# DLRM forward pass: embedding lookups, pairwise dot products, three-layer perceptron

A Trainium2 kernel in raw Bass, and a series of changes to it. Each change is traced through the code, then its result is given.

The kernel runs a batch of 512 rows, the width of `turn_ps[:, 0, :]`, as four tiles of 128, each in two units of 64. Six small "hot" tables are looked up by one-hot matmuls: the scalar engine rounds a table into `table_hi`, the vector engine puts the remainder into `table_lo`, both engines share the writing of the `one_hot` ring, and the tensor engine accumulates the products in `hot_bank(n)`. The other twenty tables are fetched by indirect DMAs on the gpsimd queue into `rows`, in groups of four, four and two per unit, then transposed into `turn_ps` and placed in `features_t`. Gram matmuls form the pair products, which are copied into `pairs` and feed three dense layers. Every order between engines and DMAs comes from explicit semaphores such as `rows_in`, `turned`, `hi_made`, `lo_made`, `one_hot_used` and `whole_made`.

## The inputs

The reference program's inputs, by name, type and shape:

~~~text
r_dense_features: float32 [512, 128]
ids: int32 [512, 26]
tbl_0: float32 [1250, 128]
tbl_1: float32 [1000, 128]
tbl_2: float32 [1250, 128]
tbl_3: float32 [1250, 128]
tbl_4: float32 [12500, 128]
tbl_5: float32 [1250, 128]
tbl_6: float32 [125000, 128]
tbl_7: float32 [1000, 128]
tbl_8: float32 [12500, 128]
tbl_9: float32 [1250, 128]
tbl_10: float32 [1250, 128]
tbl_11: float32 [1250, 128]
tbl_12: float32 [12500, 128]
tbl_13: float32 [1000, 128]
tbl_14: float32 [12500, 128]
tbl_15: float32 [12500, 128]
tbl_16: float32 [1000, 128]
tbl_17: float32 [12500, 128]
tbl_18: float32 [1250, 128]
tbl_19: float32 [1000, 128]
tbl_20: float32 [1250, 128]
tbl_21: float32 [1000, 128]
tbl_22: float32 [12500, 128]
tbl_23: float32 [1000, 128]
tbl_24: float32 [1250, 128]
tbl_25: float32 [1000, 128]
W_top1: float32 [607, 512]
b_top1: float32 [512]
W_top2: float32 [512, 256]
b_top2: float32 [256]
W_top3: float32 [256, 1]
~~~

## The kernel

This version passes the check below.

~~~python
from contextlib import ExitStack
import numpy as np
import concourse.bass as bass
from concourse import mybir
F32 = mybir.dt.float32
F32R = mybir.dt.float32r
I32 = mybir.dt.int32
ALU = mybir.AluOpType
ACT = mybir.ActivationFunctionType
TABLES = 26
FEATURES = TABLES + 1
SLOTS = 32
COLUMNS = 14
PAIR_PARTS = 4
HOT = (1, 7, 13, 16, 19, 21)
GATHERED = tuple(i for i in range(TABLES) if i not in HOT)
GATHERS = len(GATHERED) // 2
GROUPS = tuple(range(min(4, GATHERS - n)) for n in range(0, GATHERS, 4))
EARLY = (2, 4)
FEATURE_OF = (0, *(1 + i for i in HOT), *(1 + i for i in GATHERED))
def pair_places():
    for k in range(4):
        for g in range(SLOTS):
            for i in range(PAIR_PARTS):
                c = 4 * i + k
                if g >= FEATURES or c >= COLUMNS:
                    yield 32 * k + g, i, None, False
                elif c + 1 <= g <= c + 13:
                    yield 32 * k + g, i, (c, g), False
                elif c + 14 < FEATURES and g != c + 14:
                    yield 32 * k + g, i, (min(g, c + 14), max(g, c + 14)), True
                else:
                    yield 32 * k + g, i, None, False
def dlrm_program(nc, ids, table_starts, gathered_tables, hot_ids, hot_tables, dense, w_dense, w_pairs, w2, columns,
                 late_rows, y):
    batch, dim = dense.shape
    P = 128
    tiles, units, unit = batch // P, 2, 64
    hidden1, hidden2 = w_pairs.shape[2], w2.shape[1]
    n1, n2 = hidden1 // P, hidden2 // P
    quads = 8
    halves = unit // 4 // quads
    n_hot = len(HOT)
    hot_rows = [next(r for r in range(P, 0, -1) if table.shape[0] % r == 0) for table in hot_tables]
    hot_parts = [table.shape[0] // r for table, r in zip(hot_tables, hot_rows)]
    max_parts = max(hot_parts)
    n_groups = len(GROUPS)
    ring = 6
    hot_list = [(n, c) for n in range(n_hot) for c in range(hot_parts[n])]
    act_share = [i for i, (n, c) in enumerate(hot_list) if c % 4 == 3]
    assert halves == 2 and n_groups == 3 and hidden1 == 512 and 1 + n_hot + 2 * GATHERS == FEATURES
    with ExitStack() as ctx:
        def sbuf(name, shape, dt=F32):
            return ctx.enter_context(nc.sbuf_tensor(name, shape, dt))
        def psum(name, shape):
            return ctx.enter_context(nc.psum_tensor(name, shape, F32))
        def sem(name):
            return ctx.enter_context(nc.semaphore(name))
        ids_sb = sbuf("ids_sb", [P, tiles * units, GATHERS], I32)
        starts_sb = sbuf("starts_sb", [P, GATHERS], I32)
        row_at = sbuf("row_at", [P, tiles * units, GATHERS], I32)
        rows = sbuf("rows", [P, tiles * units, GATHERS, dim])
        dense_rows = sbuf("dense_rows", [P, tiles, dim])
        whole_t = sbuf("whole_t", [P, 1 + n_hot, batch])
        features_t = sbuf("features_t", [P, P, SLOTS])
        pairs = sbuf("pairs", [P, PAIR_PARTS, P])
        late_sb = sbuf("late_sb", [P, PAIR_PARTS], I32)
        w_pairs_sb = sbuf("w_pairs_sb", [P, PAIR_PARTS, hidden1])
        w_dense_sb = sbuf("w_dense_sb", [P, 2, hidden1])
        w_dense_sum = sbuf("w_dense_sum", [P, hidden1])
        w2_sb = sbuf("w2_sb", [P, n1, hidden2])
        columns_sb = sbuf("columns_sb", [P, n1 + n2 + n2])
        b1_sb, b2_sb, w3_sb = columns_sb[:, 0:n1], columns_sb[:, n1:n1 + n2], columns_sb[:, n1 + n2:n1 + 2 * n2]
        hidden1_t = sbuf("hidden1_t", [P, n1, P])
        hidden2_t = sbuf("hidden2_t", [P, n2, P])
        y_row = sbuf("y_row", [1, batch])
        ident = sbuf("ident", [P, P])
        row_ids = sbuf("row_ids", [P, n_hot, max_parts])
        hot_ids_sb = sbuf("hot_ids_sb", [P, n_hot, batch], I32)
        table_sb = sbuf("table_sb", [P, n_hot, max_parts * dim])
        table_hi = sbuf("table_hi", [P, 2, max_parts * dim], F32R)
        table_lo = sbuf("table_lo", [P, 2, max_parts * dim], F32R)
        distance = sbuf("distance", [P, batch])
        one_hot = sbuf("one_hot", [P, ring, batch], F32R)
        turn_ps = psum("turn_ps", [P, 3, 512])
        gram_ps = psum("gram_ps", [P, 2, quads, P])
        dense_ps = psum("dense_ps", [P, 512])
        ids_in, dense_in, rows_found = sem("ids_in"), sem("dense_in"), sem("rows_found")
        hot_in = [sem(f"hot_in{n}") for n in range(n_hot)]
        weights_in = sem("weights_in")
        w_dense_summed, start_zeroed = sem("w_dense_summed"), sem("start_zeroed")
        ident_zeroed, ident_made, row_ids_made = sem("ident_zeroed"), sem("ident_made"), sem("row_ids_made")
        hi_made, lo_made, distance_made = sem("hi_made"), sem("lo_made"), sem("distance_made")
        one_hot_dve, one_hot_act = sem("one_hot_dve"), sem("one_hot_act")
        one_hot_used, whole_made, dense_turned = sem("one_hot_used"), sem("whole_made"), sem("dense_turned")
        rows_in = [[sem(f"rows_in{at}_{n}") for n in range(n_groups)] for at in range(tiles * units)]
        turned = [[sem(f"turned{u}{n}") for n in range(n_groups)] for u in range(units)]
        placed_act, placed_dve, whole_placed = sem("placed_act"), sem("placed_dve"), sem("whole_placed")
        gram_done, pairs_plain, pairs_whole = sem("gram_done"), sem("pairs_plain"), sem("pairs_whole")
        layer1_done, layer1_out = sem("layer1_done"), sem("layer1_out")
        layer2_done, layer2_out = sem("layer2_done"), sem("layer2_out")
        layer3_done, y_out, y_stored = sem("layer3_done"), sem("y_out"), sem("y_stored")
        n_weight_loads = 5
        act_groups, dve_groups = range(0, n_groups, 2), range(1, n_groups, 2)
        slots = features_t[:, :, :].rearrange("p b s -> p s b")
        def wait_placed(engine, t, u, n):
            if n in act_groups:
                engine.wait_ge(placed_act, (t * units + u) * len(act_groups) + n // 2 + 1)
            else:
                engine.wait_ge(placed_dve, (t * units + u) * len(dve_groups) + n // 2 + 1)
        def place(copy, u, n):
            slot = 1 + n_hot + 8 * n
            count = 2 * len(GROUPS[n])
            src = turn_ps[:, n, 0:count * unit].rearrange("p (s b) -> p s b", b=unit)
            return copy(slots[:, slot:slot + count, u * unit:(u + 1) * unit], src)
        def pair_block(u, half, j, k, first, count):
            at = FEATURES * j + first + k
            src = gram_ps[32 * j:32 * j + 32, half, :, at:at + 4 * (count - 1) + 1:4].rearrange("p q i -> p i q")
            b = u * unit + half * quads * 4 + j
            return pairs[32 * k:32 * k + 32, 0:count, b:b + 4 * (quads - 1) + 1:4], src
        def hot_bank(n):
            return gram_ps[:, n % 2, 0:4, :].rearrange("p q c -> p (q c)")
        layer1_at = [dense_ps[:, m * P:(m + 1) * P] for m in range(n1)]
        layer2_at = [dense_ps[:, m * P:(m + 1) * P] for m in range(n2)]
        layer3_at = dense_ps[0:1, n2 * P:(n2 + 1) * P]
        last_layer1_at = [layer1_at[0], layer1_at[1], turn_ps[:, 0, 0:P], turn_ps[:, 0, P:2 * P]]
        last_layer2_at = [turn_ps[:, 1 + m, 0:P] for m in range(n2)]
        last_layer3_at = gram_ps[0:1, 0, 0, :]
        y_line = y.rearrange("(o b) c -> o (b c)", o=1)
        with nc.Block() as block:
            @block.sync
            def _(sp):
                sp.dma_start(ids_sb[:, :, :], ids).then_inc(ids_in, 16)
                sp.dma_start(starts_sb[:, :], table_starts).then_inc(ids_in, 16)
                for n, table in enumerate(hot_tables):
                    sp.dma_start(hot_ids_sb[:, n, :], hot_ids[n:n + 1, :].broadcast_to([P, batch])).then_inc(hot_in[n], 16)
                    if n > 0:
                        sp.dma_start(table_sb[0:hot_rows[n], n, 0:hot_parts[n] * dim],
                                     table.rearrange("(p c) d -> p (c d)", c=hot_parts[n])).then_inc(hot_in[n], 16)
                sp.dma_start(late_sb[:, :], late_rows).then_inc(weights_in, 16)
                sp.dma_start(w_dense_sb[:, :, :], w_dense.rearrange("c p n -> p c n")).then_inc(weights_in, 16)
                sp.dma_start(w_pairs_sb[:, :, :], w_pairs).then_inc(weights_in, 16)
                sp.dma_start(w2_sb[:, :, :], w2.rearrange("(c p) n -> p c n", p=P)).then_inc(weights_in, 16)
                with sp.Fori(0, tiles) as t:
                    sp.wait_ge(y_out, t + 1)
                    sp.dma_start(y_line[:, bass.ds(t * P, P)], y_row[0:1, bass.ds(t * P, P)]).then_inc(y_stored, 16)
                sp.wait_ge(y_stored, 16 * tiles)
            @block.gpsimd
            def _(pool):
                nc.gpsimd.memset(ident[:, :], 0.0).then_inc(ident_zeroed, 1)
                for n in range(n_hot):
                    nc.gpsimd.iota(row_ids[:, n, 0:hot_parts[n]], pattern=[[1, hot_parts[n]]], base=0,
                                   channel_multiplier=hot_parts[n], allow_small_or_imprecise_dtypes=True).then_inc(row_ids_made, 1)
                pool.wait_ge(ident_zeroed, 1)
                nc.gpsimd.affine_select(out=ident[:, :], in_=ident[:, :], compare_op=ALU.not_equal, fill=1.0,
                                        base=0, pattern=[[-1, P]], channel_multiplier=1).then_inc(ident_made, 1)
                pool.wait_ge(rows_found, 1)
                for t in range(tiles):
                    for u in range(units):
                        for n, group in enumerate(GROUPS):
                            for m in group:
                                at = t * units + u
                                pool.indirect_dma_start(rows[:, at, 4 * n + m, :], None, gathered_tables,
                                                        bass.IndirectOffsetOnAxis(ap=row_at[:, at, 4 * n + m:4 * n + m + 1], axis=0)
                                                        ).then_inc(rows_in[at][n], 16)
            @block.scalar
            def _(act):
                act.dma_start(table_sb[0:hot_rows[0], 0, 0:hot_parts[0] * dim],
                              hot_tables[0].rearrange("(p c) d -> p (c d)", c=hot_parts[0])).then_inc(hot_in[0], 16)
                act.dma_start(dense_rows[:, :, :], dense.rearrange("(t p) d -> p t d", p=P)).then_inc(dense_in, 16)
                act.dma_start(columns_sb[:, :], columns).then_inc(weights_in, 16)
                def place_groups(t, u):
                    if t >= 1:
                        act.wait_ge(gram_done, ((t - 1) * units + u + 1) * halves)
                    for n in act_groups:
                        act.wait_ge(turned[u][n], t + 1)
                        place(act.copy, u, n).then_inc(placed_act, 1)
                def one_hot_part(i):
                    n, c = hot_list[i]
                    r = hot_rows[n]
                    if i >= ring:
                        act.wait_ge(one_hot_used, i - ring + 1)
                    if act_share.index(i) >= 1:
                        act.wait_ge(one_hot_act, act_share.index(i))
                    nc.scalar.activation(distance[0:r, :], hot_ids_sb[0:r, n, :], ACT.Abs, scale=-1.0,
                                         bias=row_ids[0:r, n, c:c + 1]).then_inc(distance_made, 1)
                    act.wait_ge(distance_made, act_share.index(i) + 1)
                    nc.scalar.activation(one_hot[0:r, i % ring, :], distance[0:r, :], ACT.Relu, scale=-1.0,
                                         bias=1.0).then_inc(one_hot_act, 1)
                act.wait_ge(row_ids_made, n_hot)
                for n in range(n_hot):
                    act.wait_ge(hot_in[n], 32)
                    if n >= 2:
                        act.wait_ge(one_hot_used, sum(hot_parts[:n - 1]))
                    r, c = hot_rows[n], hot_parts[n] * dim
                    nc.scalar.activation(table_hi[0:r, n % 2, 0:c], table_sb[0:r, n, 0:c], ACT.Copy).then_inc(hi_made, 1)
                    if n == 0:
                        act.wait_ge(dense_turned, 1)
                        nc.scalar.activation(whole_t[:, 0, :], turn_ps[:, 0, :], ACT.Copy).then_inc(whole_made, 1)
                    if n >= 2:
                        nc.scalar.activation(whole_t[:, n - 1, :], hot_bank(n - 2), ACT.Copy).then_inc(whole_made, 1)
                    if n - 1 in EARLY:
                        act.wait_ge(start_zeroed, 2)
                        place_groups(0, EARLY.index(n - 1))
                    for i in act_share:
                        if hot_list[i][0] == n:
                            one_hot_part(i)
                for n in range(n_hot - 2, n_hot):
                    act.wait_ge(one_hot_used, sum(hot_parts[:n + 1]))
                    nc.scalar.activation(whole_t[:, n + 1, :], hot_bank(n), ACT.Copy).then_inc(whole_made, 1)
                act.wait_ge(weights_in, 16 * n_weight_loads)
                def plain_pairs(t, u):
                    for half in range(halves):
                        act.wait_ge(gram_done, (t * units + u) * halves + half + 1)
                        for j in range(4):
                            for k in range(4):
                                last = act.copy(*pair_block(u, half, j, k, 0, len(range(k, COLUMNS, 4))))
                            last.then_inc(pairs_plain, 1)
                def layer1_relu(t, at, one_bank):
                    for m in range(n1):
                        if one_bank and m == 0:
                            act.wait_ge(layer1_done, 2 * t + 2)
                        if not one_bank and m % 2 == 0:
                            act.wait_ge(layer1_done, 2 * t + m // 2 + 1)
                        nc.scalar.activation(hidden1_t[:, m, :], at[m], ACT.Relu, bias=b1_sb[:, m:m + 1]).then_inc(layer1_out, 1)
                def layer2_relu(t, at):
                    act.wait_ge(layer2_done, t + 1)
                    for m in range(n2):
                        nc.scalar.activation(hidden2_t[:, m, :], at[m], ACT.Relu, bias=b2_sb[:, m:m + 1]).then_inc(layer2_out, 1)
                def results(t, at, own):
                    act.wait_ge(layer3_done, t + 1)
                    nc.scalar.activation(y_row[0:1, own], at, ACT.Copy).then_inc(y_out, 1)
                for t in range(tiles):
                    last = t == tiles - 1
                    plain_pairs(t, 0)
                    if t >= 1:
                        if last:
                            layer2_relu(t - 1, layer2_at)
                        place_groups(t, 1)
                        if not last:
                            layer2_relu(t - 1, layer2_at)
                    plain_pairs(t, 1)
                    if not last:
                        place_groups(t + 1, 0)
                    if t >= 1:
                        results(t - 1, layer3_at, slice((t - 1) * P, t * P))
                    layer1_relu(t, last_layer1_at if last else layer1_at, one_bank=not last)
                layer2_relu(tiles - 1, last_layer2_at)
                results(tiles - 1, last_layer3_at, slice(batch - P, batch))
            @block.vector
            def _(dve):
                nc.vector.memset(features_t[:, :, FEATURES:SLOTS], 0.0).then_inc(start_zeroed, 1)
                nc.vector.memset(pairs[:, PAIR_PARTS - 1, :], 0.0).then_inc(start_zeroed, 1)
                dve.wait_ge(ids_in, 32)
                starts = starts_sb[:, :].rearrange("p (o g) -> p o g", o=1).broadcast_to([P, tiles * units, GATHERS])
                nc.vector.tensor_tensor(row_at[:, :, :], ids_sb[:, :, :], starts, ALU.add).then_inc(rows_found, 1)
                dve.wait_ge(row_ids_made, n_hot)
                def place_whole(t, u):
                    b = t * P + u * unit
                    nc.vector.tensor_copy(slots[:, 0:1 + n_hot, u * unit:(u + 1) * unit],
                                          whole_t[:, :, b:b + unit]).then_inc(whole_placed, 1)
                def place_groups(t, u):
                    if t >= 1:
                        dve.wait_ge(gram_done, ((t - 1) * units + u + 1) * halves)
                        place_whole(t, u)
                    for n in dve_groups:
                        dve.wait_ge(turned[u][n], t + 1)
                        place(nc.vector.tensor_copy, u, n).then_inc(placed_dve, 1)
                def low_part(n):
                    r, c = hot_rows[n], hot_parts[n] * dim
                    dve.wait_ge(hi_made, n + 1)
                    nc.vector.tensor_tensor(table_lo[0:r, n % 2, 0:c], table_sb[0:r, n, 0:c],
                                            table_hi[0:r, n % 2, 0:c].bitcast(F32), ALU.subtract).then_inc(lo_made, 1)
                low_part(0)
                for i, (n, c) in enumerate(hot_list):
                    r = hot_rows[n]
                    if c == 0:
                        dve.wait_ge(hot_in[n], 32)
                    if i not in act_share:
                        if i >= ring:
                            dve.wait_ge(one_hot_used, i - ring + 1)
                        nc.vector.tensor_scalar(one_hot[0:r, i % ring, :], hot_ids_sb[0:r, n, :], row_ids[0:r, n, c:c + 1],
                                                None, ALU.is_equal).then_inc(one_hot_dve, 1)
                    if c == hot_parts[n] // 2 + 1 and n + 1 < n_hot:
                        low_part(n + 1)
                    if c == 2 and n - 1 in EARLY:
                        dve.wait_ge(start_zeroed, 2)
                        place_groups(0, EARLY.index(n - 1))
                dve.wait_ge(weights_in, 16 * n_weight_loads)
                nc.vector.tensor_tensor(w_dense_sum[:, :], w_dense_sb[:, 0, :], w_dense_sb[:, 1, :], ALU.add).then_inc(w_dense_summed, 1)
                dve.wait_ge(whole_made, 1 + n_hot)
                def late_pairs(t, u):
                    for half in range(halves):
                        for j in range(4):
                            dve.wait_ge(pairs_plain, ((t * units + u) * halves + half) * 4 + j + 1)
                            for k in range(4):
                                count = len(range(k, FEATURES - COLUMNS, 4))
                                dst, src = pair_block(u, half, j, k, COLUMNS, count)
                                late = late_sb[32 * k:32 * k + 32, 0:count].rearrange("p (i o) -> p i o", o=1)
                                last = nc.vector.copy_predicated(dst, late.broadcast_to([32, count, quads]), src)
                        last.then_inc(pairs_whole, 1)
                place_whole(0, 0)
                place_whole(0, 1)
                for t in range(tiles):
                    late_pairs(t, 0)
                    if t >= 1:
                        place_groups(t, 1)
                    late_pairs(t, 1)
                    if t + 1 < tiles:
                        place_groups(t + 1, 0)
            @block.tensor
            def _(pe):
                def transpose_groups(t, u):
                    for n, group in enumerate(GROUPS):
                        pe.wait_ge(rows_in[t * units + u][n], 16 * len(group))
                        for m in group:
                            last = nc.tensor.transpose(turn_ps[:, n, m * P:(m + 1) * P], rows[:, t * units + u, 4 * n + m, :], ident[:, :])
                        last.then_inc(turned[u][n], 1)
                def products(t, u, first=False):
                    pe.wait_ge(whole_placed, t * units + u + 1)
                    for n in range(n_groups):
                        wait_placed(pe, t, u, n)
                    for half in range(halves):
                        if not first:
                            pe.wait_ge(pairs_whole, (t * units + u - 1) * halves + half + 1)
                        for q in range(quads):
                            b = u * unit + (half * quads + q) * 4
                            last = nc.tensor.matmul(gram_ps[:, half, q, 0:4 * FEATURES], features_t[:, b:b + 4, :],
                                                    features_t[:, b:b + 4, 0:FEATURES], start=True, stop=True)
                        last.then_inc(gram_done, 1)
                def layer1(t, at):
                    pe.wait_ge(pairs_whole, (t + 1) * units * halves)
                    for m in range(n1):
                        nc.tensor.matmul(at[m], w_dense_sum[:, m * P:(m + 1) * P], whole_t[:, 0, t * P:(t + 1) * P], start=True, stop=False)
                        for i in range(PAIR_PARTS):
                            last = nc.tensor.matmul(at[m], w_pairs_sb[:, i, m * P:(m + 1) * P], pairs[:, i, :],
                                                    start=False, stop=(i == PAIR_PARTS - 1))
                        if m % 2 == 1:
                            last.then_inc(layer1_done, 1)
                def layer2(t):
                    pe.wait_ge(layer1_out, (t + 1) * n1)
                    for m in range(n2):
                        for i in range(n1):
                            last = nc.tensor.matmul(layer2_at[m], w2_sb[:, i, m * P:(m + 1) * P],
                                                    hidden1_t[:, i, :], start=(i == 0), stop=(i == n1 - 1))
                    last.then_inc(layer2_done, 1)
                def layer3(t, at):
                    pe.wait_ge(layer2_out, (t + 1) * n2)
                    for i in range(n2):
                        last = nc.tensor.matmul(at, w3_sb[:, i:i + 1], hidden2_t[:, i, :], start=(i == 0), stop=(i == n2 - 1))
                    last.then_inc(layer3_done, 1)
                pe.wait_ge(ident_made, 1)
                pe.wait_ge(dense_in, 16)
                for t in range(tiles):
                    last = nc.tensor.transpose(turn_ps[:, 0, t * P:(t + 1) * P], dense_rows[:, t, :], ident[:, :])
                last.then_inc(dense_turned, 1)
                for i, (n, c) in enumerate(hot_list):
                    r = hot_rows[n]
                    if c == 0:
                        pe.wait_ge(lo_made, n + 1)
                        if n >= 2:
                            pe.wait_ge(whole_made, n)
                    if i in act_share:
                        pe.wait_ge(one_hot_act, act_share.index(i) + 1)
                    else:
                        pe.wait_ge(one_hot_dve, i + 1 - len([a for a in act_share if a < i]))
                    nc.tensor.matmul(hot_bank(n), table_hi[0:r, n % 2, c * dim:(c + 1) * dim],
                                     one_hot[0:r, i % ring, :], start=(c == 0), stop=False)
                    nc.tensor.matmul(hot_bank(n), table_lo[0:r, n % 2, c * dim:(c + 1) * dim],
                                     one_hot[0:r, i % ring, :], start=False, stop=(c == hot_parts[n] - 1)).then_inc(one_hot_used, 1)
                    if c == hot_parts[n] - 1 and n in EARLY:
                        u = EARLY.index(n)
                        pe.wait_ge(whole_made, 1)
                        if u == 1:
                            for g in range(n_groups):
                                wait_placed(pe, 0, 0, g)
                        transpose_groups(0, u)
                pe.wait_ge(whole_made, 1 + n_hot)
                pe.wait_ge(w_dense_summed, 1)
                for t in range(tiles):
                    last = t == tiles - 1
                    products(t, 0, first=(t == 0))
                    if t >= 1:
                        if last:
                            layer2(t - 1)
                        transpose_groups(t, 1)
                        if not last:
                            layer2(t - 1)
                    products(t, 1)
                    if not last:
                        transpose_groups(t + 1, 0)
                    if t >= 1:
                        layer3(t - 1, layer3_at)
                        pe.wait_ge(y_out, t)
                    layer1(t, last_layer1_at if last else layer1_at)
                for i in range(n1):
                    pe.wait_ge(layer1_out, (tiles - 1) * n1 + i + 1)
                    for m in range(n2):
                        last = nc.tensor.matmul(last_layer2_at[m], w2_sb[:, i, m * P:(m + 1) * P],
                                                hidden1_t[:, i, :], start=(i == 0), stop=(i == n1 - 1))
                last.then_inc(layer2_done, 1)
                layer3(tiles - 1, last_layer3_at)
def kernel(**inputs):
    import numpy as _np
    import concourse.bacc as _bacc
    from concourse import mybir as _mybir
    from concourse.bass_utils import run_bass_kernel_spmd as _run
    nc = _bacc.Bacc("TRN2", target_bir_lowering=False, num_devices=1)
    arrays = {}
    def give(name, a):
        a = _np.ascontiguousarray(a)
        arrays[f"in_{name}"] = a
        return nc.dram_tensor(f"in_{name}", a.shape, _mybir.dt.from_np(a.dtype), kind="ExternalInput").ap()
    w1 = _np.asarray(inputs["W_top1"])
    dim = inputs["r_dense_features"].shape[1]
    pair_row = {}
    for a in range(FEATURES):
        for b in range(a + 1, FEATURES):
            pair_row[a, b] = dim + len(pair_row)
    w_pairs = _np.zeros((128, PAIR_PARTS, w1.shape[1]), w1.dtype)
    late_rows = _np.zeros((128, PAIR_PARTS), _np.int32)
    for p, i, pair, late in pair_places():
        if pair is not None:
            w_pairs[p, i] = w1[pair_row[tuple(sorted(FEATURE_OF[s] for s in pair))]]
            late_rows[p, i] = late
    w_dense = _np.stack([w1[:dim], w1[dim + len(pair_row):]])
    columns = _np.concatenate([_np.asarray(inputs[n]).reshape(-1, 128).T for n in ("b_top1", "b_top2", "W_top3")], axis=1)
    tables = [_np.asarray(inputs[f"tbl_{i}"]) for i in range(TABLES)]
    ids = _np.asarray(inputs["ids"])
    gather_ids = ids[:, list(GATHERED)].reshape(-1, 64, GATHERS, 2).transpose(3, 1, 0, 2).reshape(128, -1, GATHERS)
    starts = _np.cumsum([0] + [tables[i].shape[0] for i in GATHERED])[:-1].astype(_np.int32)
    table_starts = _np.repeat(starts.reshape(GATHERS, 2).T, 64, axis=0)
    args = [
        give("ids", gather_ids),
        give("table_starts", table_starts),
        give("gathered_tables", _np.concatenate([tables[i] for i in GATHERED])),
        give("hot_ids", ids.T[list(HOT)]),
        [give(f"tbl_{i}", tables[i]) for i in HOT],
        give("dense", inputs["r_dense_features"]),
        give("w_dense", w_dense),
        give("w_pairs", w_pairs),
        give("w2", inputs["W_top2"]),
        give("columns", columns),
        give("late_rows", late_rows),
    ]
    y = nc.dram_tensor("y", (inputs["ids"].shape[0], 1), _mybir.dt.float32, kind="ExternalOutput").ap()
    dlrm_program(nc, *args, y)
    r = _run(nc, [arrays], core_ids=[0])
    return r.results[0]["y"]
~~~

## The check

Each version is built for the chip and then run in the instruction-level simulator with its race detector on. The run must end, and the outputs must be finite and agree with the reference within bounds. A version can fail by a data race (a PSUM bank conflict among them), a semaphore race, a deadlock, NaN or inf, wrong values, a read of memory that it has not written, or a refusal by the build. The simulator fills memory that was never written with NaN and refuses most reads of bytes that still belong to an earlier tile.

## Change 1, to the kernel above

~~~diff
--- before.py
+++ after.py
@@ -93,7 +93,7 @@
         hi_made, lo_made, distance_made = sem("hi_made"), sem("lo_made"), sem("distance_made")
         one_hot_dve, one_hot_act = sem("one_hot_dve"), sem("one_hot_act")
         one_hot_used, whole_made, dense_turned = sem("one_hot_used"), sem("whole_made"), sem("dense_turned")
-        rows_in = [[sem(f"rows_in{at}_{n}") for n in range(n_groups)] for at in range(tiles * units)]
+        rows_in = [[sem(f"rows_in{u}{n}") for n in range(n_groups)] for u in range(units)]
         turned = [[sem(f"turned{u}{n}") for n in range(n_groups)] for u in range(units)]
         placed_act, placed_dve, whole_placed = sem("placed_act"), sem("placed_dve"), sem("whole_placed")
         gram_done, pairs_plain, pairs_whole = sem("gram_done"), sem("pairs_plain"), sem("pairs_whole")
@@ -162,7 +162,7 @@
                                 at = t * units + u
                                 pool.indirect_dma_start(rows[:, at, 4 * n + m, :], None, gathered_tables,
                                                         bass.IndirectOffsetOnAxis(ap=row_at[:, at, 4 * n + m:4 * n + m + 1], axis=0)
-                                                        ).then_inc(rows_in[at][n], 16)
+                                                        ).then_inc(rows_in[u][n], 16)
             @block.scalar
             def _(act):
                 act.dma_start(table_sb[0:hot_rows[0], 0, 0:hot_parts[0] * dim],
@@ -312,7 +312,7 @@
             def _(pe):
                 def transpose_groups(t, u):
                     for n, group in enumerate(GROUPS):
-                        pe.wait_ge(rows_in[t * units + u][n], 16 * len(group))
+                        pe.wait_ge(rows_in[u][n], (t + 1) * 16 * len(group))
                         for m in group:
                             last = nc.tensor.transpose(turn_ps[:, n, m * P:(m + 1) * P], rows[:, t * units + u, 4 * n + m, :], ident[:, :])
                         last.then_inc(turned[u][n], 1)
~~~

This change replaces the per-tile `rows_in` semaphores with one per unit and group, which all tiles increment and on which `transpose_groups` waits for a count that grows with `t`. Two things are to be checked: whether `rows_in[u][n]` reaches `(t + 1) * 16 * len(group)` only once tile `t`'s gathers have landed, and whether each transpose reads the slice of `rows` that those counted gathers write.

`pool.wait_ge(rows_found, 1)` is the last wait on the gather queue, so it issues ten gathers for each `t` and `u`, tile after tile, without pausing. Group 0 holds four gathers. Tile 0 adds 4 × 16 = 64 to `rows_in[0][0]`, and tile 1 adds another 64 to the same semaphore while tile 0's gathers can still be in flight. For `t = 0` the tensor engine waits for 64. The Trainium skill, "DMA: Bandwidth & Descriptors", states that each 16 consists of +1 writes from engines that finish independently, and that a later DMA's early completions can fill the count awaited for an earlier one. Increments of tile 1 can therefore stand in for shares of tile 0 that have not landed.

The gathers write `rows[:, at, 4 * n + m, :]` with `at = t * units + u`, and the transposes read `rows[:, t * units + u, 4 * n + m, :]`. The indices agree, yet the wait in front of the transposes does not prove that slice complete. The wait on `rows_in[0][0]` is a semaphore race, and a transpose can read rows that have not arrived.

Verdict: it fails with a semaphore race.

Result: the version failed with a semaphore race.

~~~text
SemaphoreRace: PE (I-1318) waits for semaphore $123 rows_in00 >= 64, which can be met by Pool (I-103) (incremented it to 16), Pool (I-106) (incremented it to 32), Pool (I-109) (incremented it to 48), Pool (I-112) (incremented it to 64) and also by Pool (I-163) (incremented it to 80), Pool (I-166) (incremented it to 96), Pool (I-169) (incremented it to 112), Pool (I-172) (incremented it to 128): on hardware the wait may pass after either.
~~~

## Change 2, to the kernel above

~~~diff
--- before.py
+++ after.py
@@ -78,8 +78,8 @@
         row_ids = sbuf("row_ids", [P, n_hot, max_parts])
         hot_ids_sb = sbuf("hot_ids_sb", [P, n_hot, batch], I32)
         table_sb = sbuf("table_sb", [P, n_hot, max_parts * dim])
-        table_hi = sbuf("table_hi", [P, 2, max_parts * dim], F32R)
-        table_lo = sbuf("table_lo", [P, 2, max_parts * dim], F32R)
+        table_hi = sbuf("table_hi", [P, 3, max_parts * dim], F32R)
+        table_lo = sbuf("table_lo", [P, 3, max_parts * dim], F32R)
         distance = sbuf("distance", [P, batch])
         one_hot = sbuf("one_hot", [P, ring, batch], F32R)
         turn_ps = psum("turn_ps", [P, 3, 512])
@@ -187,27 +187,33 @@
                     act.wait_ge(distance_made, act_share.index(i) + 1)
                     nc.scalar.activation(one_hot[0:r, i % ring, :], distance[0:r, :], ACT.Relu, scale=-1.0,
                                          bias=1.0).then_inc(one_hot_act, 1)
+                def high_part(n):
+                    act.wait_ge(hot_in[n], 32)
+                    if n >= 3:
+                        act.wait_ge(one_hot_used, sum(hot_parts[:n - 2]))
+                    r, c = hot_rows[n], hot_parts[n] * dim
+                    nc.scalar.activation(table_hi[0:r, n % 3, 0:c], table_sb[0:r, n, 0:c], ACT.Copy).then_inc(hi_made, 1)
+                def copy_whole(n):
+                    act.wait_ge(one_hot_used, sum(hot_parts[:n + 1]))
+                    nc.scalar.activation(whole_t[:, n + 1, :], hot_bank(n), ACT.Copy).then_inc(whole_made, 1)
+                high_part(0)
+                act.wait_ge(dense_turned, 1)
+                nc.scalar.activation(whole_t[:, 0, :], turn_ps[:, 0, :], ACT.Copy).then_inc(whole_made, 1)
+                high_part(1)
                 act.wait_ge(row_ids_made, n_hot)
                 for n in range(n_hot):
-                    act.wait_ge(hot_in[n], 32)
-                    if n >= 2:
-                        act.wait_ge(one_hot_used, sum(hot_parts[:n - 1]))
-                    r, c = hot_rows[n], hot_parts[n] * dim
-                    nc.scalar.activation(table_hi[0:r, n % 2, 0:c], table_sb[0:r, n, 0:c], ACT.Copy).then_inc(hi_made, 1)
-                    if n == 0:
-                        act.wait_ge(dense_turned, 1)
-                        nc.scalar.activation(whole_t[:, 0, :], turn_ps[:, 0, :], ACT.Copy).then_inc(whole_made, 1)
-                    if n >= 2:
-                        nc.scalar.activation(whole_t[:, n - 1, :], hot_bank(n - 2), ACT.Copy).then_inc(whole_made, 1)
+                    share = [i for i in act_share if hot_list[i][0] == n]
+                    one_hot_part(share[0])
+                    if n >= 1:
+                        copy_whole(n - 1)
+                    if n + 2 < n_hot:
+                        high_part(n + 2)
+                    for i in share[1:]:
+                        one_hot_part(i)
                     if n - 1 in EARLY:
                         act.wait_ge(start_zeroed, 2)
                         place_groups(0, EARLY.index(n - 1))
-                    for i in act_share:
-                        if hot_list[i][0] == n:
-                            one_hot_part(i)
-                for n in range(n_hot - 2, n_hot):
-                    act.wait_ge(one_hot_used, sum(hot_parts[:n + 1]))
-                    nc.scalar.activation(whole_t[:, n + 1, :], hot_bank(n), ACT.Copy).then_inc(whole_made, 1)
+                copy_whole(n_hot - 1)
                 act.wait_ge(weights_in, 16 * n_weight_loads)
                 def plain_pairs(t, u):
                     for half in range(halves):
@@ -269,8 +275,8 @@
                 def low_part(n):
                     r, c = hot_rows[n], hot_parts[n] * dim
                     dve.wait_ge(hi_made, n + 1)
-                    nc.vector.tensor_tensor(table_lo[0:r, n % 2, 0:c], table_sb[0:r, n, 0:c],
-                                            table_hi[0:r, n % 2, 0:c].bitcast(F32), ALU.subtract).then_inc(lo_made, 1)
+                    nc.vector.tensor_tensor(table_lo[0:r, n % 3, 0:c], table_sb[0:r, n, 0:c],
+                                            table_hi[0:r, n % 3, 0:c].bitcast(F32), ALU.subtract).then_inc(lo_made, 1)
                 low_part(0)
                 for i, (n, c) in enumerate(hot_list):
                     r = hot_rows[n]
@@ -281,9 +287,9 @@
                             dve.wait_ge(one_hot_used, i - ring + 1)
                         nc.vector.tensor_scalar(one_hot[0:r, i % ring, :], hot_ids_sb[0:r, n, :], row_ids[0:r, n, c:c + 1],
                                                 None, ALU.is_equal).then_inc(one_hot_dve, 1)
-                    if c == hot_parts[n] // 2 + 1 and n + 1 < n_hot:
+                    if c == 1 and n + 1 < n_hot:
                         low_part(n + 1)
-                    if c == 2 and n - 1 in EARLY:
+                    if c == 4 and n - 1 in EARLY:
                         dve.wait_ge(start_zeroed, 2)
                         place_groups(0, EARLY.index(n - 1))
                 dve.wait_ge(weights_in, 16 * n_weight_loads)
~~~

This change gives `table_hi` and `table_lo` three slots, writes them by `n % 3` through `high_part` and `low_part`, and reorders the scalar and vector engines' hot-table work. Two things are to be checked: whether the hot-table matmuls read the slots written for their table, and whether the waits in `high_part`, `copy_whole` and `low_part` can all be met in the new order.

`high_part` and `low_part` write slot `n % 3`, while the hot-table matmuls of the kernel read `table_hi[0:r, n % 2, ...]` and `table_lo[0:r, n % 2, ...]`. Table 2 is written to slot 2 and read from slot 0, and slot 0's next writer is table 3. Before chunk 0 of table 2 the tensor engine waits for `lo_made` 3, `whole_made` 2 and the one-hot writes up to that chunk. `low_part(3)` is the fourth `lo_made`, issued after chunk 1's one-hot, so these waits do not cover it. In the other direction, `low_part(3)` waits for `hi_made` 4, and `high_part(3)` waits for no matmul past table 0's; chunk 1's ring wait stops four chunks short of table 2. Neither order is enforced.

In trip `n`, `copy_whole(n - 1)` and `high_part(n + 2)` wait for matmuls of tables below `n`, whose inputs were issued earlier. `low_part(n + 1)` waits for `high_part(n + 1)`, one trip earlier or before the loop. These waits can be met.

So the `table_lo` matmul of table 2 races with `low_part(3)` on slot 0. The wrong table's values are a second fault, visible only in the final outputs.

Verdict: it fails with a data race.

Result: the version failed with a data race.

~~~text
RaceCondition: Single-core race (core 0)
READ(table_lo) without proper synchronization with prior op WRITE(table_lo) which is DVE instruction #21, but this READ is only synchronized with DVE instructions through #19.
Prior Instruction I-828 : DVE TensorTensor wait:S[hi_made]>=4 out=[dt.float32r@table_lo_set:[[3072, 125], [1, 1024]]] in=[dt.float32@table_sb_set+3072:[[6144, 125], [1, 1024]], dt.float32@table_hi_set:[[3072, 125], [1, 1024]]] op=AluOpType.subtract  update:S[lo_made]++1
Current Instruction I-1297 :  PE Matmult out=[dt.float32@gram_ps_set:[[2048, 128], [1, 512]]] in=[dt.float32r@one_hot_set+2048:[[3072, 125], [1, 512]], dt.float32r@table_lo_set:[[3072, 125], [1, 128]]] start_tensor_calc=False stop_tensor_calc=False tile_size=(128, 128) tile_position=(0, 0)  update:S[one_hot_used]++1
~~~

## Change 3, to the kernel above

~~~diff
--- before.py
+++ after.py
@@ -78,8 +78,8 @@
         row_ids = sbuf("row_ids", [P, n_hot, max_parts])
         hot_ids_sb = sbuf("hot_ids_sb", [P, n_hot, batch], I32)
         table_sb = sbuf("table_sb", [P, n_hot, max_parts * dim])
-        table_hi = sbuf("table_hi", [P, 2, max_parts * dim], F32R)
-        table_lo = sbuf("table_lo", [P, 2, max_parts * dim], F32R)
+        table_hi = sbuf("table_hi", [P, 3, max_parts * dim], F32R)
+        table_lo = sbuf("table_lo", [P, 3, max_parts * dim], F32R)
         distance = sbuf("distance", [P, batch])
         one_hot = sbuf("one_hot", [P, ring, batch], F32R)
         turn_ps = psum("turn_ps", [P, 3, 512])
@@ -187,27 +187,33 @@
                     act.wait_ge(distance_made, act_share.index(i) + 1)
                     nc.scalar.activation(one_hot[0:r, i % ring, :], distance[0:r, :], ACT.Relu, scale=-1.0,
                                          bias=1.0).then_inc(one_hot_act, 1)
+                def high_part(n):
+                    act.wait_ge(hot_in[n], 32)
+                    if n >= 3:
+                        act.wait_ge(one_hot_used, sum(hot_parts[:n - 2]))
+                    r, c = hot_rows[n], hot_parts[n] * dim
+                    nc.scalar.activation(table_hi[0:r, n % 3, 0:c], table_sb[0:r, n, 0:c], ACT.Copy).then_inc(hi_made, 1)
+                def copy_whole(n):
+                    act.wait_ge(one_hot_used, sum(hot_parts[:n + 1]))
+                    nc.scalar.activation(whole_t[:, n + 1, :], hot_bank(n), ACT.Copy).then_inc(whole_made, 1)
+                high_part(0)
+                act.wait_ge(dense_turned, 1)
+                nc.scalar.activation(whole_t[:, 0, :], turn_ps[:, 0, :], ACT.Copy).then_inc(whole_made, 1)
+                high_part(1)
                 act.wait_ge(row_ids_made, n_hot)
                 for n in range(n_hot):
-                    act.wait_ge(hot_in[n], 32)
-                    if n >= 2:
-                        act.wait_ge(one_hot_used, sum(hot_parts[:n - 1]))
-                    r, c = hot_rows[n], hot_parts[n] * dim
-                    nc.scalar.activation(table_hi[0:r, n % 2, 0:c], table_sb[0:r, n, 0:c], ACT.Copy).then_inc(hi_made, 1)
-                    if n == 0:
-                        act.wait_ge(dense_turned, 1)
-                        nc.scalar.activation(whole_t[:, 0, :], turn_ps[:, 0, :], ACT.Copy).then_inc(whole_made, 1)
-                    if n >= 2:
-                        nc.scalar.activation(whole_t[:, n - 1, :], hot_bank(n - 2), ACT.Copy).then_inc(whole_made, 1)
+                    share = [i for i in act_share if hot_list[i][0] == n]
+                    one_hot_part(share[0])
+                    if n >= 1:
+                        copy_whole(n - 1)
+                    if n + 2 < n_hot:
+                        high_part(n + 2)
+                    for i in share[1:]:
+                        one_hot_part(i)
                     if n - 1 in EARLY:
                         act.wait_ge(start_zeroed, 2)
                         place_groups(0, EARLY.index(n - 1))
-                    for i in act_share:
-                        if hot_list[i][0] == n:
-                            one_hot_part(i)
-                for n in range(n_hot - 2, n_hot):
-                    act.wait_ge(one_hot_used, sum(hot_parts[:n + 1]))
-                    nc.scalar.activation(whole_t[:, n + 1, :], hot_bank(n), ACT.Copy).then_inc(whole_made, 1)
+                copy_whole(n_hot - 1)
                 act.wait_ge(weights_in, 16 * n_weight_loads)
                 def plain_pairs(t, u):
                     for half in range(halves):
@@ -281,9 +287,9 @@
                             dve.wait_ge(one_hot_used, i - ring + 1)
                         nc.vector.tensor_scalar(one_hot[0:r, i % ring, :], hot_ids_sb[0:r, n, :], row_ids[0:r, n, c:c + 1],
                                                 None, ALU.is_equal).then_inc(one_hot_dve, 1)
-                    if c == hot_parts[n] // 2 + 1 and n + 1 < n_hot:
+                    if c == 1 and n + 1 < n_hot:
                         low_part(n + 1)
-                    if c == 2 and n - 1 in EARLY:
+                    if c == 4 and n - 1 in EARLY:
                         dve.wait_ge(start_zeroed, 2)
                         place_groups(0, EARLY.index(n - 1))
                 dve.wait_ge(weights_in, 16 * n_weight_loads)
@@ -364,9 +370,9 @@
                         pe.wait_ge(one_hot_act, act_share.index(i) + 1)
                     else:
                         pe.wait_ge(one_hot_dve, i + 1 - len([a for a in act_share if a < i]))
-                    nc.tensor.matmul(hot_bank(n), table_hi[0:r, n % 2, c * dim:(c + 1) * dim],
+                    nc.tensor.matmul(hot_bank(n), table_hi[0:r, n % 3, c * dim:(c + 1) * dim],
                                      one_hot[0:r, i % ring, :], start=(c == 0), stop=False)
-                    nc.tensor.matmul(hot_bank(n), table_lo[0:r, n % 2, c * dim:(c + 1) * dim],
+                    nc.tensor.matmul(hot_bank(n), table_lo[0:r, n % 3, c * dim:(c + 1) * dim],
                                      one_hot[0:r, i % ring, :], start=False, stop=(c == hot_parts[n] - 1)).then_inc(one_hot_used, 1)
                     if c == hot_parts[n] - 1 and n in EARLY:
                         u = EARLY.index(n)
~~~

This change triples-buffers `table_hi` and `table_lo` by `n % 3` in `high_part` and the matmuls, and moves the high parts, low parts, bank copies and early placements. Two things are to be checked: whether each slot's previous matmuls have finished before `high_part` and `low_part` rewrite it, and whether the waits on `hi_made`, `one_hot_used` and `whole_made` form no cycle among the engines.

`high_part(3)` is the first to rewrite a `table_hi` slot, and it waits for `one_hot_used` to reach `sum(hot_parts[:1])`, every matmul of table 0. The kernel's `low_part` keeps `table_lo[0:r, n % 2, 0:c]`, so `low_part(2)` rewrites slot 0. `high_part(2)` has no `one_hot_used` wait, and chunk 1's ring wait leaves table 0's last four chunks uncovered.

In trip `n`, `copy_whole(n - 1)` and `high_part(n + 2)` wait for matmuls of tables below `n`; `low_part(n + 1)` waits for `high_part(n + 1)`, issued one trip earlier or before the loop. No cycle forms.

The matmuls read `table_lo[0:r, n % 3, c * dim:(c + 1) * dim]`, slots 0, 1 and 2 for tables 0, 1 and 2, while `low_part` fills slots 0 and 1. At table 2, chunk 0, the first matmul finds `table_hi` slot 2 filled by `high_part(2)`. The second takes `table_lo` slot 2, which was never written. The lost order on slot 0 is a second fault.

Verdict: it reads memory that it has not written, or goes out of bounds.

Result: the version read memory that it had not written, or went out of bounds.

~~~text
RuntimeError: Attempt to read data for sbuf tensor table_lo (id: 28) accessed memory that's uninitialized
~~~

## Change 4, to the kernel above

~~~diff
--- before.py
+++ after.py
@@ -93,7 +93,7 @@
         hi_made, lo_made, distance_made = sem("hi_made"), sem("lo_made"), sem("distance_made")
         one_hot_dve, one_hot_act = sem("one_hot_dve"), sem("one_hot_act")
         one_hot_used, whole_made, dense_turned = sem("one_hot_used"), sem("whole_made"), sem("dense_turned")
-        rows_in = [[sem(f"rows_in{at}_{n}") for n in range(n_groups)] for at in range(tiles * units)]
+        rows_in = [[sem(f"rows_in{u}{n}") for n in range(n_groups)] for u in range(units)]
         turned = [[sem(f"turned{u}{n}") for n in range(n_groups)] for u in range(units)]
         placed_act, placed_dve, whole_placed = sem("placed_act"), sem("placed_dve"), sem("whole_placed")
         gram_done, pairs_plain, pairs_whole = sem("gram_done"), sem("pairs_plain"), sem("pairs_whole")
@@ -158,11 +158,13 @@
                 for t in range(tiles):
                     for u in range(units):
                         for n, group in enumerate(GROUPS):
+                            if t >= 1:
+                                pool.wait_ge(turned[u][n], t)
                             for m in group:
                                 at = t * units + u
-                                pool.indirect_dma_start(rows[:, at, 4 * n + m, :], None, gathered_tables,
+                                pool.indirect_dma_start(rows[:, u, 4 * n + m, :], None, gathered_tables,
                                                         bass.IndirectOffsetOnAxis(ap=row_at[:, at, 4 * n + m:4 * n + m + 1], axis=0)
-                                                        ).then_inc(rows_in[at][n], 16)
+                                                        ).then_inc(rows_in[u][n], 16)
             @block.scalar
             def _(act):
                 act.dma_start(table_sb[0:hot_rows[0], 0, 0:hot_parts[0] * dim],
@@ -312,9 +314,9 @@
             def _(pe):
                 def transpose_groups(t, u):
                     for n, group in enumerate(GROUPS):
-                        pe.wait_ge(rows_in[t * units + u][n], 16 * len(group))
+                        pe.wait_ge(rows_in[u][n], (t + 1) * 16 * len(group))
                         for m in group:
-                            last = nc.tensor.transpose(turn_ps[:, n, m * P:(m + 1) * P], rows[:, t * units + u, 4 * n + m, :], ident[:, :])
+                            last = nc.tensor.transpose(turn_ps[:, n, m * P:(m + 1) * P], rows[:, u, 4 * n + m, :], ident[:, :])
                         last.then_inc(turned[u][n], 1)
                 def products(t, u, first=False):
                     pe.wait_ge(whole_placed, t * units + u + 1)
~~~

This change gathers every tile into `rows[:, u]`, shares `rows_in` across tiles, and makes the gather queue wait on `turned[u][n]` from the second tile on. Two things are to be checked: whether the wait on `turned[u][n]` orders each gather after the transposes that read the same `rows` bytes, and whether `rows_in[u][n]` reaches each awaited count only through gathers of tiles up to `t`.

For `t >= 1`, before tile `t`'s gathers of group `n`, the gather queue runs `pool.wait_ge(turned[u][n], t)`. The tensor engine adds 1 to `turned[u][n]` on the group's last transpose, once per tile, so the value `t` marks tiles 0 to `t - 1`. The Trainium skill, "TensorE: Matmul & The Clock Gate", states that matmuls, of which a transpose is one, start and complete in program order; the last one's increment therefore covers its group. `rows[:, u, 4 * n + m, :]` has been read before the next tile's gather is issued.

`rows_in[u][0]` grows by 4 × 16 = 64 per tile, and the waits ask for 64, 128, 192 and 256. Tile `t + 1`'s gathers need `turned[u][0]` at `t + 1`, which the tensor engine gives only after passing its wait for tile `t`. While that wait is pending, the gathers issued supply at most `(t + 1) * 64`, so the count means that all have landed. Group 1 does the same, and group 2 in steps of 32. Gathers and transposes take `(t, u)` in one order, each gather from tile 1 on waiting on the transpose two places earlier, so the two queues cannot deadlock.

Verdict: it passes the check.

Result: the version passed the check.
